# A change to a kernel

A Trainium2 kernel in raw Bass. Each change is traced through the code before it is run; then its result is given, and at the end why.

## The inputs

From the reference program:

~~~python
kernel_name = 'mk_xattn_seq_d1_seqx_r4_dbc7b7'
~~~

The reference program's inputs, by name, type and shape:

~~~text
x: float32 [16, 128, 320]
ctx_2048: float32 [16, 128, 512]
L0_xattn_to_q_w: float32 [320, 320]
L0_xattn_to_k_w: float32 [512, 320]
L0_xattn_to_v_w: float32 [512, 320]
L0_xattn_to_k_object_w: float32 [512, 320]
L0_xattn_to_v_object_w: float32 [512, 320]
L0_xattn_to_k_others_w: float32 [512, 320]
L0_xattn_to_v_others_w: float32 [512, 320]
L0_xattn_to_k_ip_w: float32 [512, 320]
L0_xattn_to_v_ip_w: float32 [512, 320]
L0_xattn_to_out_w: float32 [320, 320]
L0_xattn_to_out_b: float32 [320]
~~~

## The kernel

This version passes the check below. Parts that the changes do not touch are left out, as marked.

~~~python
from contextlib import ExitStack
import numpy as np
import concourse.bass as bass
from concourse import mybir
F32 = mybir.dt.float32
F32R = mybir.dt.float32r
BF16 = mybir.dt.bfloat16
ALU = mybir.AluOpType
ACT = mybir.ActivationFunctionType
AX_X = mybir.AxisListType.X
B, S, C, CA = 16, 128, 320, 512
H, HD = 20, 16
G = 4
N_TXT, N_OBJ, N_OTH = 77, 4, 4
N_IP = S - N_TXT - N_OBJ - N_OTH
N_BIG = N_TXT + N_IP
N_SML = N_OBJ
PAIRS = B // 2
T2 = 2 * S
SCALE = 1.0 / float(np.sqrt(HD))
KC = CA // 128
XC = [128, 128, C - 256]
HT = 4
NT = H // HT
SLOTS_Q = [0, 0, 0, 1, 1, 2]
SLOTS_K = [0, 1, 2, 0, 1, 0]
KS = 16 * len(SLOTS_Q)
HH = H // 2
MS = 3 * G
MR = MS * HH
OW = (G + 1) * HD
RELAY = 12 * 16
N_VDMA = 4 * 16
class Pair:
    def __init__(self, index, parity, use):
        self.i, self.par, self.use = index, parity, use
def pair(i):
    return Pair(i, i % 2, i // 2)
def build(nc, xT, xn, cM, cS, wq, wkt, wvt, wki, wvi, wko, wvo, wkh, wvh, wo, bo, ident_d, krow_d, ind_d, out):
    ctx = ExitStack()
    with ctx:
        def sb(name, shape, dt=F32):
            return ctx.enter_context(nc.sbuf_tensor(name, shape, dt))
        def ps(name, shape):
            return ctx.enter_context(nc.psum_tensor(name, shape, F32))
        def sem(name):
            return ctx.enter_context(nc.semaphore(name))
# ... lines 48 to 69 left out
        xb = cS_then_xb[:, :].rearrange("p (b n) -> p b n", b=2)
        qp = sb("qp", [128, 3, 3, T2], BF16)
        kp = sb("kp", [128, 3, 3, 2, S], BF16)
        ksm = sb("ksm", [128, 3, 3, B, 2 * N_SML], BF16)
        qr = sb("qr", [128, 3, T2])
        kr = sb("kr", [128, 3, 2, N_BIG])
        qst = [sb(f"qst{p}", [KS + MS, H, T2], BF16) for p in range(2)]
        kst = [sb(f"kst{p}", [KS + MS, H, T2], BF16) for p in range(2)]
        vbd = sb("vbd", [128, 2, 2, G + 1, C])
        vip = sb("vip", [2 * N_IP, C])
        vsm_then_os = sb("vsm_then_os", [128, 2 * C])
        vsm = vsm_then_os[0:B * N_SML, :].rearrange("p (g n) -> p g n", g=2)
        vs_dram = nc.dram_tensor("vs_dram", (PAIRS, 2, 2 * N_SML, C), F32, kind="Internal").ap()
# ... lines 83 to 85 left out
        mT = sb("mT", [MR, 2, 128], BF16)
        pT = wks_then_pT[:, :].rearrange("p (t j s) -> p t j s", t=NT, j=HT)
        rz = sb("rz", [128, 2, HT, G])
        og = wvs_then_og[:, :].rearrange("p (b h g d) -> p b h g d", b=2, h=H, g=G)
        os = vsm_then_os[:, :].rearrange("p (h y d) -> p h y d", h=H, y=2)
# ... lines 91 to 94 left out
        res = sb("res", [128, 2, C])
        ps_s = [ps(f"ps_s{k}", [128, HT, S]) for k in range(2)]
        ps_t = [ps(f"ps_t{k}", [128, HT, S]) for k in range(2)]
        ps_o = [ps(f"ps_o{k}", [128, 512]) for k in range(2)]
        ps_p = [ps(f"ps_p{k}", [128, 512]) for k in range(2)]
# ... lines 100 to 106 left out
        q_done, k_done, v_done = sem("q_done"), sem("k_done"), sem("v_done")
        q_hi, k_hi, q_rest, k_rest = sem("q_hi"), sem("k_hi"), sem("q_rest"), sem("k_rest")
        q_mid, k_mid, k_small = sem("q_mid"), sem("k_mid"), sem("k_small")
        q_parts, k_parts = sem("q_parts"), sem("k_parts")
        q_st = [sem(f"q_st{p}") for p in range(2)]
        k_st = [sem(f"k_st{p}") for p in range(2)]
        v_put, vip_out = sem("v_put"), sem("vip_out")
        v_in = [sem(f"v_in{p}") for p in range(2)]
# ... lines 115 to 124 left out
        @block.sync
        def _(sp):
            xn_v = xn.rearrange("(p b q) n -> p b q n", b=2, q=S)
            out_v = out.rearrange("(p b q) n -> p b q n", b=2, q=S)
            def addresses(i, *tensors):
                if not isinstance(i, int):
                    for t in tensors:
                        sp.snap(i * (t.size() // t.shape[0]) * 4)
            def load_x_turned(i, p):
                sp.dma_start(xT_sb[:, p, 0:2, :], xT[i, 0:256, :].rearrange("(k p) t -> p k t", p=128)).then_inc(x_in[p], 16)
                sp.dma_start(xT_sb[0:XC[2], p, 2, :], xT[i, 256:C, :]).then_inc(x_in[p], 16)
            def load_tokens(i, p):
                load_x_turned(i, p)
                sp.dma_start(cT_sb[:, p, :, :], cM[i].rearrange("(k p) t -> p k t", p=128)).then_inc(c_in[p], 16)
            def load_next(q):
                addresses(q.i, xT, cM)
                sp.wait_ge(v_done, 3 * (q.i - 1))
                load_tokens(q.i, q.par)
            def stack(q, parts, slots, to, parts_done, done):
                for c in range(2):
                    sp.wait_ge(parts_done, 2 * q.i + 1 + c)
                    for n, part in enumerate(slots):
                        rows = slice(16 * n, 16 * n + 16)
                        if c == 0:
                            sp.dma_start(to[q.par][rows, 0:16, :], parts[:, part, 0:2, :]).then_inc(done[q.par], 16)
                        else:
                            sp.dma_start(to[q.par][rows, 16:H, :], parts[0:XC[2], part, 2, :]).then_inc(done[q.par], 16)
            kp_v = kp[:, :, :, :, :].rearrange("p a c b t -> p a c (b t)")
            def stack_q(q):
                stack(q, qp, SLOTS_Q, qst, q_parts, q_st)
            def stack_k(q):
                sp.wait_ge(k_small, 2 * q.i + 1)
                stack(q, kp_v, SLOTS_K, kst, k_parts, k_st)
            def spread_v(q):
                for g in range(2):
                    k0 = N_BIG + g * N_SML
                    sp.dma_start(vbd[k0:k0 + N_SML, q.par, :, 2 + g, :],
                                 vs_dram[q.i, :, g * N_SML:(g + 1) * N_SML, :].rearrange("b t n -> t b n"))\
                      .then_inc(v_in[q.par], 16)
                sp.wait_ge(vip_out, q.i + 1)
                for b in range(2):
                    sp.dma_start(vbd[N_TXT:N_BIG, q.par, b, 1, :], vip[b * N_IP:(b + 1) * N_IP, :])\
                      .then_inc(v_in[q.par], 16)
            def load_x(a, b):
                sp.dma_start(xn_sb[:, b, :], xn_v[a, b]).then_inc(xn_in[b], 16)
            def store(a, b):
                sp.wait_ge(res_done, 2 * a + b + 1)
                sp.dma_start(out_v[a, b], res[:, b, :]).then_inc(stored[b], 16)
            def step(q, a, first=False):
                if a is not None:
                    if not first:
                        sp.wait_ge(xb_done, 2 * a - 1)
                    load_x(a, 0)
                if q is not None:
                    stack_k(q)
                    stack_q(q)
                if a is not None:
                    if not first:
                        store(a - 1, 1)
                        sp.wait_ge(xb_done, 2 * a)
                    load_x(a, 1)
                if q is not None:
                    if not (isinstance(q.i, int) and q.i < 2):
                        sp.wait_ge(pv_done, 2 * NT * (q.i - 1))
                    spread_v(q)
                if a is not None:
                    store(a, 0)
            sp.dma_start(cS_sb[:, :, :], cS.rearrange("(k p) t -> p k t", p=128)).then_inc(w_ks, 16)
            for g, wk in enumerate((wko, wkh)):
                sp.dma_start(wks_sb[:, g, :, :], wk.rearrange("(k p) n -> p k n", p=128)).then_inc(w_ks, 16)
            sp.dma_start(cT_sb[:, 0, :, :], cM[0].rearrange("(k p) t -> p k t", p=128)).then_inc(c_in[0], 16)
            for g, wk in enumerate((wkt, wki)):
                sp.dma_start(wk_sb[g][:, :, :], wk.rearrange("(k p) n -> p k n", p=128)).then_inc(w_k, 16)
            sp.dma_start(wq_sb[:, 0:2, :], wq[0:256, :].rearrange("(k p) n -> p k n", p=128)).then_inc(w_q, 16)
            sp.dma_start(wq_sb[0:XC[2], 2, :], wq[256:C, :]).then_inc(w_q, 16)
            load_x_turned(0, 0)
            for g, wv in enumerate((wvo, wvh)):
                sp.dma_start(wvs_sb[:, g, :, :], wv.rearrange("(k p) n -> p k n", p=128)).then_inc(w_vs, 16)
            for g, wv in enumerate((wvt, wvi)):
                sp.dma_start(wv_sb[g][:, :, :], wv.rearrange("(k p) n -> p k n", p=128)).then_inc(w_v, 16)
            sp.dma_start(ident[:, :], ident_d).then_inc(consts, 16)
# ... lines 206 to 211 left out
            sp.dma_start(wo_sb[:, 0:2, :], wo[0:256, :].rearrange("(k p) n -> p k n", p=128)).then_inc(w_o, 16)
            sp.dma_start(wo_sb[0:XC[2], 2, :], wo[256:C, :]).then_inc(w_o, 16)
            sp.wait_ge(casts, 3)
            for p in range(2):
                sp.dma_start(kst[p][KS:KS + MS, :, :], krow[:, :].rearrange("r (o t) -> r o t", o=1)
                             .to_broadcast([MS, H, T2])).then_inc(krow_in, 16)
            stack_k(pair(0))
# ... lines 219 to 226 left out
            load_next(pair(2))
            step(pair(1), 0, first=True)
            load_next(pair(3))
            step(pair(2), 1)
# ... lines 231 to 241 left out
        def _(pe):
            def passes(q, plain, halves, m):
                if isinstance(q.i, int) and q.i == 0:
                    return [plain]
                (s, t) = halves
                return [(s[0], t[0]), (s[0], t[1]), (s[1], t[0])]
            def q_chunk(q, to, c):
                w, pairs = XC[c], passes(q, (wq_sb, xT_sb[:, q.par, :, :]), (wq_h, [x[:, :, :] for x in xT_h]), None)
                n = 0
                for wt, xt in pairs:
                    for k in range(3):
                        mm = nc.tensor.matmul(to, wt[0:XC[k], k, c * 128:c * 128 + w], xt[0:XC[k], k, :],
                                              start=(n == 0), stop=(n == 3 * len(pairs) - 1))
                        n += 1
                return mm
            def project_q01(q):
                pe.wait_ge(k_rest, 2 * q.i + 1)
                if isinstance(q.i, int) and q.i == 0:
                    pe.wait_ge(w_q, 32)
                    pe.wait_ge(x_in[0], 32)
                else:
                    pe.wait_ge(x_lo, 2 * q.i)
                for c in range(2):
                    mm = q_chunk(q, ps_p[0][:, c * T2:(c + 1) * T2], c)
                mm.then_inc(q_done, 1)
            def project_q2(q):
                pe.wait_ge(k_rest, 2 * q.i + 2)
                q_chunk(q, ps_p[1][0:XC[2], 0:T2], 2).then_inc(q_done, 1)
            def k_chunk(q, bank, at, c):
                w = XC[c]
                view = ps_p[bank][0:w, at:at + T2].rearrange("p (b t) -> p b t", b=2)
                for g, (t0, n) in enumerate(((0, N_TXT), (N_TXT, N_IP))):
                    rhs = cT_sb[:, q.par, :, 2 * t0:2 * (t0 + n)].rearrange("p k (b t) -> p k b t", b=2)
                    for k in range(KC):
                        mm = nc.tensor.matmul(view[:, :, t0:t0 + n], wk_sb[g][:, k, c * 128:c * 128 + w],
                                              rhs[:, k, :, :], start=(k == 0), stop=(k == KC - 1))
                return mm
            def project_k01(q):
                pe.wait_ge(c_in[q.par], 16 * (q.use + 1))
                if not (isinstance(q.i, int) and q.i == 0):
                    pe.wait_ge(vip_out, q.i)
                k_chunk(q, 0, 0, 0)
                k_chunk(q, 0, T2, 1).then_inc(k_done, 1)
            def project_k2(q):
                if not (isinstance(q.i, int) and q.i == 0):
                    pe.wait_ge(v_put, 2 * q.i)
                k_chunk(q, 1, 0, 2).then_inc(k_done, 1)
            def project_v(q, n):
                if n < 2:
                    pe.wait_ge(q_rest, 2 * q.i + 1 + n)
                else:
                    pe.wait_ge(v_put, 2 * q.i + 1)
                if n == 0 and not (isinstance(q.i, int) and q.i == 0):
# ... lines 295 to 303 left out
                mm.then_inc(v_done, 1)
            def score_tile(a, b, t, fresh):
                n = 2 * a.i + b
                if t >= 2:
# ... lines 308 to 318 left out
            def turn_maxima(a, b):
                n = 2 * a.i + b
                pe.wait_ge(m_parts, n + 1)
                for half in range(2):
                    mm = nc.tensor.matmul(ps_s[1][0:MR, half, :], mp[:, half, :, :, :].rearrange("p a g h -> p (a g h)"),
                                          identb[:, :], start=True, stop=True)
                mm.then_inc(mt_done, 1)
            def exp_tile(a, b, t, fresh):
                n = 2 * a.i + b
                bank = t_bank(b, 1 + t)
# ... lines 329 to 341 left out
                mm.then_inc(t_done, 1)
            def value_tile(a, b, t, fresh):
                n = 2 * a.i + b
                bank = (n0(b) + t) % 2
# ... lines 346 to 356 left out
            def turn_heads(n, b):
                pe.wait_ge(t_exp, NT * n)
                pe.wait_ge(o_sum, n)
                flat = ps_t[t_bank(b, 0)][:, :, :].rearrange("p j t -> p (j t)")
                for c in range(3):
                    mm = nc.tensor.transpose(flat[0:XC[c], c * 128:(c + 1) * 128],
                                             on[:, 1 - b, c * 128:c * 128 + XC[c]], ident[:, :])
                mm.then_inc(ot_done, 1)
            def output(n, b, last=False):
                if not last:
                    pe.wait_ge(t_exp, NT * n + NT - 1)
                pe.wait_ge(ot_out, n)
                flat = ps_t[t_bank(b, NT + 1)][:, :, :].rearrange("p j t -> p (j t)")
                for c in range(3):
                    mm = nc.tensor.matmul(flat[:, 0:C], oT[0:XC[c], 1 - b, c, :], wo_sb[0:XC[c], c, :],
                                          start=(c == 0), stop=(c == 2))
                mm.then_inc(out_done, 1)
            def attend(a, b, fresh, nxt, nb):
                n = 2 * a.i + b
                if nxt is not None:
                    if nb == 0:
                        pe.wait_ge(q_st[nxt.par], RELAY * (nxt.use + 1))
                        pe.wait_ge(k_st[nxt.par], RELAY * (nxt.use + 1))
                    score_tile(nxt, nb, 0, False)
                    score_tile(nxt, nb, 1, False)
                for t in range(NT):
                    value_tile(a, b, t, fresh)
                    if t + 2 < NT:
                        exp_tile(a, b, t + 2, fresh)
                        if nxt is not None:
                            score_tile(nxt, nb, t + 2, False)
                if not fresh:
                    output(n, b)
                if nxt is not None:
                    turn_maxima(nxt, nb)
            def step(q, a, first=False):
                if q is not None:
                    project_k01(q)
                    project_k2(q)
                if not first:
                    turn_heads(2 * a.i, 0)
                exp_tile(a, 0, 0, first)
                if q is not None:
                    project_q01(q)
                exp_tile(a, 0, 1, first)
                if q is not None:
                    project_q2(q)
                attend(a, 0, first, a, 1)
                if q is not None:
                    project_v(q, 0)
                    project_v(q, 1)
                turn_heads(2 * a.i + 1, 1)
                if q is not None:
                    project_v(q, 2)
                for t in range(2):
                    exp_tile(a, 1, t, False)
                attend(a, 1, False, q, 0)
            pe.wait_ge(w_ks, 48)
            pe.wait_ge(casts, 1)
            small_k = ps_s[0][:, :, :].rearrange("p j t -> p (j t)")
            for g in range(2):
                for c in range(3):
                    w = XC[c]
                    view = small_k[0:w, c * 128:(c + 1) * 128].rearrange("p (b r) -> p b r", b=B)
                    rhs = cS_sb[:, :, g * B * N_SML:(g + 1) * B * N_SML].rearrange("p k (b t) -> p k b t", b=B)
# ... lines 422 to 441 left out
            pe.wait_ge(sm_vout, 2)
            pe.wait_ge(q_st[0], RELAY)
            pe.wait_ge(k_st[0], RELAY)
            for t in range(NT):
                score_tile(pair(0), 0, t, True)
# ... lines 447 to 452 left out
            pe.wait_ge(w_o, 32)
            step(pair(1), pair(0), first=True)
            with pe.Fori(0, (PAIRS - 2) // 2) as j:
                step(Pair(2 + 2 * j, 0, 1 + j), Pair(1 + 2 * j, 1, j))
# ... lines 457 to 461 left out
        def _(act):
            def q_high(q, c):
                act.wait_ge(q_done, 2 * q.i + 1 + c)
                if c == 0:
                    if not (isinstance(q.i, int) and q.i == 0):
                        act.wait_ge(q_st[1 - q.par], RELAY * (q.use + q.par))
                    nc.scalar.activation(qp[:, 0, 0:2, :].rearrange("p c t -> p (c t)"), ps_p[0][:, :],
                                         ACT.Copy).then_inc(q_hi, 1)
                else:
                    nc.scalar.activation(qp[0:XC[2], 0, 2, :], ps_p[1][0:XC[2], 0:T2], ACT.Copy).then_inc(q_hi, 1)
            def k_high(q, c):
                act.wait_ge(k_done, 2 * q.i + 1 + c)
                if c == 0:
                    if not (isinstance(q.i, int) and q.i == 0):
                        act.wait_ge(k_st[1 - q.par], RELAY * (q.use + q.par))
                    src = ps_p[0][:, :].rearrange("p (m t) -> p m t", t=S)
                    dst = kp[:, 0, 0:2, :, :].rearrange("p c b t -> p (c b) t")
                    nc.scalar.activation(dst[:, :, 0:N_BIG], src[:, :, 0:N_BIG], ACT.Copy).then_inc(k_hi, 1)
                    small = ksm[:, :, :, :, :].rearrange("p a c (i b) r -> p i (a c) b r", b=2)
                    nc.scalar.activation(kp[:, :, :, :, N_BIG:S].rearrange("p a c b r -> p (a c) b r"),
                                         small[:, q.i, :, :, :], ACT.Copy).then_inc(k_small, 2)
                else:
                    src = ps_p[1][0:XC[2], 0:T2].rearrange("p (m t) -> p m t", t=S)
                    nc.scalar.activation(kp[0:XC[2], 0, 2, :, 0:N_BIG], src[:, :, 0:N_BIG], ACT.Copy).then_inc(k_hi, 1)
            def q_middle(q, c):
                act.wait_ge(q_rest, 2 * q.i + 1 + c)
                rows, cs = (128, slice(0, 2)) if c == 0 else (XC[2], slice(2, 3))
                nc.scalar.activation(qp[0:rows, 1, cs, :], qr[0:rows, cs, :], ACT.Copy).then_inc(q_mid, 1)
            def k_middle(q, c):
                act.wait_ge(k_rest, 2 * q.i + 1 + c)
                rows, cs = (128, slice(0, 2)) if c == 0 else (XC[2], slice(2, 3))
                nc.scalar.activation(kp[0:rows, 1, cs, :, 0:N_BIG].rearrange("p c b t -> p (c b) t"),
                                     kr[0:rows, cs, :, :].rearrange("p c b t -> p (c b) t"), ACT.Copy).then_inc(k_mid, 1)
            def v_text(q, b):
                act.wait_ge(v_done, 3 * q.i + 1 + b)
                nc.scalar.activation(vbd[0:N_TXT, q.par, b, 0, :], ps_p[b][0:N_TXT, 0:C], ACT.Copy).then_inc(v_put, 1)
            def v_image(q):
                act.wait_ge(v_done, 3 * q.i + 3)
                if not (isinstance(q.i, int) and q.i == 0):
                    act.wait_ge(v_in[1 - q.par], N_VDMA * (q.use + q.par))
                nc.scalar.activation(vip[:, :], ps_p[0][0:2 * N_IP, 0:C], ACT.Copy).then_inc(vip_out, 1)
            def heads_out(n, b):
                act.wait_ge(ot_done, n)
                flat = ps_t[t_bank(b, 0)][:, :, :].rearrange("p j t -> p (j t)")
                dst = oT[:, 1 - b, :, :].rearrange("p c t -> p (c t)")
                nc.scalar.activation(dst[:, 0:256], flat[:, 0:256], ACT.Copy)
                nc.scalar.activation(dst[0:XC[2], 256:384], flat[0:XC[2], 256:384], ACT.Copy).then_inc(ot_out, 1)
            def maxima_out(a, b):
                n = 2 * a.i + b
                act.wait_ge(mt_done, n + 1)
                if not (first_pair(a) and b == 0):
                    act.wait_ge(m_st, 16 * n)
                nc.scalar.activation(mT[:, :, :], ps_s[1][0:MR, 0:2, :], ACT.Copy).then_inc(mt_out, 1)
                act.wait_ge(mt_out, n + 1)
                act.dma_start(qst[a.par][KS:KS + MS, :, b * S:(b + 1) * S],
                              mT[:, :, :].rearrange("p f q -> p (f q)")).then_inc(m_st, 16)
            def exponentials(a, b, t, fresh):
                n = 2 * a.i + b
                bank = t_bank(b, 1 + t)
                act.wait_ge(t_done, NT * n + t + 1)
                if not fresh:
                    act.wait_ge(pv_done, NT * (n - 1) + t + 1)
                nc.scalar.activation(pT[:, t, :, :], ps_t[bank][:, :, :], ACT.Exp, scale=SCALE)\
                  .then_inc(t_exp, 1)
            def high_halves(q):
                act.wait_ge(x_in[q.par], 32 * (q.use + 1))
                act.wait_ge(q_done, 2 * q.i)
                nc.scalar.activation(xT_h[0][:, 0:2, :], xT_sb[:, q.par, 0:2, :], ACT.Copy).then_inc(x_hi, 1)
                nc.scalar.activation(xT_h[0][0:XC[2], 2, :], xT_sb[0:XC[2], q.par, 2, :], ACT.Copy).then_inc(x_hi, 1)
            def high_context(q):
                act.wait_ge(c_in[q.par], 16 * (q.use + 1))
                act.wait_ge(v_done, 3 * q.i)
                nc.scalar.activation(cT_h[0][:, :, :], cT_sb[:, q.par, :, :], ACT.Copy).then_inc(c_hi, 1)
            def attend(a, b, fresh, nxt, nb):
                for t in range(2, NT):
                    exponentials(a, b, t, fresh)
                if nxt is not None:
                    maxima_out(nxt, nb)
            def step(q, a, first=False):
                if q is not None:
                    high_halves(q)
                    high_context(q)
                    k_high(q, 0)
                    k_middle(q, 0)
                    k_high(q, 1)
                if not first:
                    heads_out(2 * a.i, 0)
                if q is not None:
                    k_middle(q, 1)
                exponentials(a, 0, 0, first)
                if q is not None:
                    q_high(q, 0)
                exponentials(a, 0, 1, first)
                if q is not None:
                    q_middle(q, 0)
                    q_high(q, 1)
                    q_middle(q, 1)
                attend(a, 0, first, a, 1)
                if q is not None:
                    v_text(q, 0)
                    v_text(q, 1)
                heads_out(2 * a.i + 1, 1)
                exponentials(a, 1, 0, False)
                if q is not None:
                    v_image(q)
                exponentials(a, 1, 1, False)
                attend(a, 1, False, q, 0)
            act.wait_ge(sm_k, 1)
            small_k = ps_s[0][:, :, :].rearrange("p j t -> p (j t)")
            nc.scalar.activation(ksm[:, 0, :, :, :].rearrange("p c b r -> p (c b r)"), small_k[:, 0:384],
                                 ACT.Copy).then_inc(sm_hi, 1)
            act.wait_ge(sm_parts, 1)
            k_high(pair(0), 0)
            k_middle(pair(0), 0)
            k_high(pair(0), 1)
            k_middle(pair(0), 1)
            q_high(pair(0), 0)
            q_middle(pair(0), 0)
            q_high(pair(0), 1)
            q_middle(pair(0), 1)
            for g in range(2):
                act.wait_ge(sm_v, g + 1)
# ... lines 584 to 589 left out
            nc.scalar.activation(wq_h[0][:, 0:2, :], wq_sb[:, 0:2, :], ACT.Copy).then_inc(w_hi, 1)
            nc.scalar.activation(wq_h[0][0:XC[2], 2, :], wq_sb[0:XC[2], 2, :], ACT.Copy).then_inc(w_hi, 1)
            for g in range(2):
                nc.scalar.activation(wv_h[g][0][:, :, :], wv_sb[g][:, :, :], ACT.Copy).then_inc(w_hi, 1)
            step(pair(1), pair(0), first=True)
            with act.Fori(0, (PAIRS - 2) // 2) as j:
                step(Pair(2 + 2 * j, 0, 1 + j), Pair(1 + 2 * j, 1, j))
# ... lines 597 to 600 left out
        def _(dve):
            def q_low(q, c):
                dve.wait_ge(q_hi, 2 * q.i + 1 + c)
                if not (isinstance(q.i, int) and q.i == 0):
                    dve.wait_ge(q_parts, 2 * q.i)
                if c == 0:
                    nc.vector.tensor_tensor(qr[:, 0:2, :].rearrange("p c t -> p (c t)"), ps_p[0][:, :],
                                            qp[:, 0, 0:2, :].rearrange("p c t -> p (c t)"), ALU.subtract).then_inc(q_rest, 1)
                else:
                    nc.vector.tensor_tensor(qr[0:XC[2], 2, :], ps_p[1][0:XC[2], 0:T2], qp[0:XC[2], 0, 2, :],
                                            ALU.subtract).then_inc(q_rest, 1)
            def k_low(q, c):
                dve.wait_ge(k_hi, 2 * q.i + 1 + c)
                if not (isinstance(q.i, int) and q.i == 0):
                    dve.wait_ge(k_parts, 2 * q.i)
                if c == 0:
                    src = ps_p[0][:, :].rearrange("p (m t) -> p m t", t=S)
                    hi = kp[:, 0, 0:2, :, :].rearrange("p c b t -> p (c b) t")
                    dst = kr[:, 0:2, :, :].rearrange("p c b t -> p (c b) t")
                    nc.vector.tensor_tensor(dst, src[:, :, 0:N_BIG], hi[:, :, 0:N_BIG], ALU.subtract).then_inc(k_rest, 1)
                else:
                    src = ps_p[1][0:XC[2], 0:T2].rearrange("p (m t) -> p m t", t=S)
                    nc.vector.tensor_tensor(kr[0:XC[2], 2, :, :], src[:, :, 0:N_BIG], kp[0:XC[2], 0, 2, :, 0:N_BIG],
                                            ALU.subtract).then_inc(k_rest, 1)
            def maxima(a, b, t, fresh):
                n = 2 * a.i + b
                dve.wait_ge(s_done, NT * n + t + 1)
                if t == 0 and not fresh:
                    dve.wait_ge(m_parts, n)
                src, hs = ps_s[t % 2], slice(t * HT, (t + 1) * HT)
                nc.vector.tensor_reduce(nm[:, hs, 0:1], src[:, :, 0:N_TXT], AX_X, ALU.max, negate=True)
                nc.vector.tensor_reduce(nm[:, hs, 1:2], src[:, :, N_TXT:N_BIG], AX_X, ALU.max, negate=True)
                nc.vector.tensor_reduce(nm[:, hs, 2:4], src[:, :, N_BIG:S].rearrange("p j (g t) -> p j g t", g=2),
                                        AX_X, ALU.max, negate=True).then_inc(s_max, 1)
            def split_maxima(a, b, link):
                n = 2 * a.i + b
                nm_v = nm[:, :, :].rearrange("p (h f) g -> p f g h", f=2)
                if link == 0:
                    dve.wait_ge(s_max, NT * (n + 1))
                    nc.vector.tensor_copy(mp[:, :, 0, :, :], nm_v).then_inc(m_chain, 1)
                elif link == 1:
                    dve.wait_ge(m_chain, 3 * n + 1)
                    nc.vector.tensor_tensor(nmr[:, :, :, :], nm_v, mp[:, :, 0, :, :], ALU.subtract).then_inc(m_chain, 1)
                elif link == 2:
                    dve.wait_ge(m_chain, 3 * n + 2)
                    nc.vector.tensor_copy(mp[:, :, 1, :, :], nmr[:, :, :, :]).then_inc(m_chain, 1)
                else:
                    dve.wait_ge(m_chain, 3 * n + 3)
                    nc.vector.tensor_tensor(mp[:, :, 2, :, :], nmr[:, :, :, :], mp[:, :, 1, :, :], ALU.subtract).then_inc(m_parts, 1)
            def heads_of(bank):
                return ps_o[bank][:, 0:HT * OW].rearrange("p (j w) -> p j w", w=OW)
            def invert(a, b, t):
                n = 2 * a.i + b
                bank = (n0(b) + t) % 2
                dve.wait_ge(pv_done, NT * n + t + 1)
                nc.vector.reciprocal(rz[:, bank, :, :], heads_of(bank)[:, :, G * HD:G * HD + G]).then_inc(z_inv, 1)
            def normalise(a, b, t, fresh):
                n = 2 * a.i + b
                bank = (n0(b) + t) % 2
                if t == 0 and not fresh and not (first_pair(a) and b == 1):
                    dve.wait_ge(o_sum, n - 1)
                dve.wait_ge(z_inv, NT * n + t + 1)
                nc.vector.tensor_tensor(og[:, b, t * HT:(t + 1) * HT, :, :].rearrange("p j g d -> p (j g) d"),
                                        heads_of(bank)[:, :, 0:G * HD].rearrange("p j (g d) -> p j g d", g=G),
                                        rz[:, bank, :, :].rearrange("p j (g o) -> p j g o", o=1).to_broadcast([128, HT, G, HD]),
                                        ALU.mult).then_inc(o_norm, 1)
            def result(n, b):
                dve.wait_ge(out_done, n)
                dve.wait_ge(xb_done, n)
                flat = ps_t[t_bank(b, NT + 1)][:, :, :].rearrange("p j t -> p (j t)")
                nc.vector.tensor_tensor(res[:, 1 - b, :], flat[:, 0:C], xb[:, 1 - b, :], ALU.add).then_inc(res_done, 1)
            def attend(a, b, fresh, nxt, nb):
                if nxt is not None:
                    maxima(nxt, nb, 0, False)
                for t in range(NT):
                    ahead = nxt is not None and t + 1 < NT
                    if ahead:
                        maxima(nxt, nb, t + 1, False)
                    tail = nxt is not None and t >= NT - 2
                    if tail:
                        split_maxima(nxt, nb, 2 * (t - NT + 2))
                    invert(a, b, t)
                    if tail:
                        split_maxima(nxt, nb, 2 * (t - NT + 2) + 1)
                    normalise(a, b, t, fresh)
                if not fresh:
                    if b == 1 and not first_pair(a):
                        dve.wait_ge(stored[0], 16 * a.i)
                    if b == 0 and not second_pair(a):
                        dve.wait_ge(stored[1], 16 * (a.i - 1))
                    result(2 * a.i + b, b)
            def step(q, a, first=False):
                if q is not None:
                    for c in range(2):
                        k_low(q, c)
                    for c in range(2):
                        q_low(q, c)
                attend(a, 0, first, a, 1)
                attend(a, 1, False, q, 0)
            small_k = ps_s[0][:, :, :].rearrange("p j t -> p (j t)")
            nc.vector.memset(small_k, 0.0).then_inc(casts, 1)
            dve.wait_ge(sm_hi, 1)
            nc.vector.tensor_tensor(ksr.rearrange("p c b r -> p (c b r)"), small_k[:, 0:384],
                                    ksm[:, 0, :, :, :].rearrange("p c b r -> p (c b r)"), ALU.subtract).then_inc(sm_rest, 1)
            for c in range(2):
                k_low(pair(0), c)
            for c in range(2):
                q_low(pair(0), c)
            dve.wait_ge(consts, 48)
            nc.vector.tensor_copy(identb[:, :], ident[:, :]).then_inc(casts, 1)
            nc.vector.tensor_copy(krow[:, :], krow_f[:, :]).then_inc(casts, 1)
            for t in range(NT):
                maxima(pair(0), 0, t, True)
            for link in range(4):
                split_maxima(pair(0), 0, link)
            dve.wait_ge(w_hi, 4)
            nc.vector.tensor_tensor(wq_h[1][:, 0:2, :], wq_sb[:, 0:2, :], wq_h[0][:, 0:2, :].bitcast(F32),
                                    ALU.subtract).then_inc(w_lo, 1)
            nc.vector.tensor_tensor(wq_h[1][0:XC[2], 2, :], wq_sb[0:XC[2], 2, :], wq_h[0][0:XC[2], 2, :].bitcast(F32),
                                    ALU.subtract).then_inc(w_lo, 1)
            for g in range(2):
                nc.vector.tensor_tensor(wv_h[g][1][:, :, :], wv_sb[g][:, :, :], wv_h[g][0][:, :, :].bitcast(F32),
                                        ALU.subtract).then_inc(w_lo, 1)
            step(pair(1), pair(0), first=True)
            step(pair(2), pair(1))
            step(pair(3), pair(2))
            with dve.Fori(0, (PAIRS - 4) // 2) as j:
                step(Pair(4 + 2 * j, 0, 2 + j), Pair(3 + 2 * j, 1, 1 + j))
                step(Pair(5 + 2 * j, 1, 2 + j), Pair(4 + 2 * j, 0, 2 + j))
            step(None, pair(PAIRS - 1))
            dve.wait_ge(stored[1], 16 * (PAIRS - 1))
            result(B, 0)
        @block.gpsimd
        def _(pool):
            def sum_groups(n, b):
                pool.wait_ge(o_norm, NT * (n + 1))
                g_v = og[:, b, :, :, :].rearrange("p h (x y) d -> p h x (y d)", x=2)
                s_v = os[:, :, :, :].rearrange("p h y d -> p h (y d)")
                nc.gpsimd.tensor_tensor(s_v, g_v[:, :, 0, :], g_v[:, :, 1, :], ALU.add).then_inc(o_half, 1)
                pool.wait_ge(o_half, n + 1)
                nc.gpsimd.tensor_tensor(on[:, b, :].rearrange("p (h d) -> p h d", d=HD), os[:, :, 0, :], os[:, :, 1, :],
                                        ALU.add).then_inc(o_sum, 1)
            def add_bias(a, b):
                pool.wait_ge(xn_in[b], 16 * (a + 1))
                nc.gpsimd.tensor_tensor(xb[:, b, :], xn_sb[:, b, :], bias[:, :], ALU.add).then_inc(xb_done, 1)
            def q_split(q):
                for c in range(2):
                    rows, cs = (128, slice(0, 2)) if c == 0 else (XC[2], slice(2, 3))
                    pool.wait_ge(q_mid, 2 * q.i + 1 + c)
                    nc.gpsimd.tensor_tensor(qp[0:rows, 2, cs, :], qr[0:rows, cs, :], qp[0:rows, 1, cs, :],
                                            ALU.subtract).then_inc(q_parts, 1)
            def k_split(q):
                for c in range(2):
                    rows, cs = (128, slice(0, 2)) if c == 0 else (XC[2], slice(2, 3))
                    def view(x):
                        return x.rearrange("p c b t -> p (c b) t")
                    rest = view(kr[0:rows, cs, :, :])
                    mid = view(kp[0:rows, 1, cs, :, 0:N_BIG])
                    pool.wait_ge(k_mid, 2 * q.i + 1 + c)
                    nc.gpsimd.tensor_tensor(view(kp[0:rows, 2, cs, :, 0:N_BIG]), rest, mid, ALU.subtract).then_inc(k_parts, 1)
            def low_halves(q):
                for c in range(2):
                    rows, cs = (128, slice(0, 2)) if c == 0 else (XC[2], slice(2, 3))
                    pool.wait_ge(x_hi, 2 * q.i - 1 + c)
                    nc.gpsimd.tensor_tensor(xT_h[1][0:rows, cs, :], xT_sb[0:rows, q.par, cs, :],
                                            xT_h[0][0:rows, cs, :].bitcast(F32), ALU.subtract).then_inc(x_lo, 1)
            def low_context(q):
                pool.wait_ge(c_hi, q.i)
                nc.gpsimd.tensor_tensor(cT_h[1][:, :, :], cT_sb[:, q.par, :, :], cT_h[0][:, :, :].bitcast(F32),
                                        ALU.subtract).then_inc(c_lo, 1)
            def finish(a, b):
                n = 2 * a.i + b - 1
                if not (first_pair(a) or (second_pair(a) and b == 0)):
                    pool.wait_ge(ot_done, n - 1)
                    pool.wait_ge(res_done, n - 1)
                sum_groups(n, 1 - b)
                add_bias(a.i - (1 - b), 1 - b)
            def step(q, a, first=False):
                if not first:
                    finish(a, 0)
                if q is not None:
                    low_halves(q)
                    k_split(q)
                    low_context(q)
                    q_split(q)
                finish(a, 1)
            nc.gpsimd.memset(vbd[:, :, :, 0:G, :].rearrange("p q b g n -> p (q b) (g n)"), 0.0).then_inc(zeros, 1)
            pool.wait_ge(sm_rest, 1)
            nc.gpsimd.tensor_copy(ksm[:, 1, :, :, :], ksr).then_inc(sm_mid, 1)
            pool.wait_ge(sm_mid, 1)
            nc.gpsimd.tensor_tensor(ksm[:, 2, :, :, :], ksr, ksm[:, 1, :, :, :], ALU.subtract).then_inc(sm_parts, 1)
            k_split(pair(0))
            q_split(pair(0))
            pool.wait_ge(consts, 48)
            pool.wait_ge(sm_dram, 32)
            step(pair(1), pair(0), first=True)
            step(pair(2), pair(1))
            step(pair(3), pair(2))
            with pool.Fori(0, (PAIRS - 4) // 2) as j:
                step(Pair(4 + 2 * j, 0, 2 + j), Pair(3 + 2 * j, 1, 1 + j))
                step(Pair(5 + 2 * j, 1, 2 + j), Pair(4 + 2 * j, 0, 2 + j))
            step(None, pair(PAIRS - 1))
            pool.wait_ge(ot_done, B - 2)
            sum_groups(B - 1, 1)
            pool.wait_ge(res_done, B - 2)
            add_bias(PAIRS - 1, 1)
def t_bank(b, position):
    return (b * (NT + 2) + position) % 2
def n0(b):
    return b * NT
def first_pair(a):
    return isinstance(a.i, int) and a.i == 0
def second_pair(a):
    return isinstance(a.i, int) and a.i == 1
def kernel(**inputs):
# ... lines 816 to 847 left out
    for name, a in arrays.items():
        args.append(nc.dram_tensor("in_" + name, a.shape, F32, kind="ExternalInput").ap())
    out = nc.dram_tensor("out_0", (B * S, C), F32, kind="ExternalOutput").ap()
# ... lines 851 to 854 left out
~~~

## The check

Each version is built for the chip and then run in the instruction-level simulator with its race detector on. The run must end, and the outputs must be finite and agree with the reference within bounds. A version can fail by a data race, a semaphore race, a deadlock, NaN or inf, wrong values, a read of memory that it has not written, or a refusal by the build. The simulator fills memory that was never written with NaN and refuses most reads of bytes that still belong to an earlier tile.

## Change 1, to the kernel above

~~~diff
--- before.py
+++ after.py
@@ -140,21 +140,22 @@
                 addresses(q.i, xT, cM)
                 sp.wait_ge(v_done, 3 * (q.i - 1))
                 load_tokens(q.i, q.par)
-            def stack(q, parts, slots, to, parts_done, done):
+            def stack(q, parts, slots, to, part_done, done):
                 for c in range(2):
-                    sp.wait_ge(parts_done, 2 * q.i + 1 + c)
-                    for n, part in enumerate(slots):
-                        rows = slice(16 * n, 16 * n + 16)
-                        if c == 0:
-                            sp.dma_start(to[q.par][rows, 0:16, :], parts[:, part, 0:2, :]).then_inc(done[q.par], 16)
-                        else:
-                            sp.dma_start(to[q.par][rows, 16:H, :], parts[0:XC[2], part, 2, :]).then_inc(done[q.par], 16)
+                    for part in range(3):
+                        sp.wait_ge(part_done[part], 2 * q.i + 1 + c)
+                        for n in [n for n in range(len(slots)) if slots[n] == part]:
+                            rows = slice(16 * n, 16 * n + 16)
+                            if c == 0:
+                                sp.dma_start(to[q.par][rows, 0:16, :], parts[:, part, 0:2, :]).then_inc(done[q.par], 16)
+                            else:
+                                sp.dma_start(to[q.par][rows, 16:H, :], parts[0:XC[2], part, 2, :]).then_inc(done[q.par], 16)
             kp_v = kp[:, :, :, :, :].rearrange("p a c b t -> p a c (b t)")
             def stack_q(q):
-                stack(q, qp, SLOTS_Q, qst, q_parts, q_st)
+                stack(q, qp, SLOTS_Q, qst, (q_hi, q_mid, q_parts), q_st)
             def stack_k(q):
                 sp.wait_ge(k_small, 2 * q.i + 1)
-                stack(q, kp_v, SLOTS_K, kst, k_parts, k_st)
+                stack(q, kp_v, SLOTS_K, kst, (k_hi, k_mid, k_parts), k_st)
             def spread_v(q):
                 for g in range(2):
                     k0 = N_BIG + g * N_SML
@@ -532,9 +533,11 @@
                 act.wait_ge(c_in[q.par], 16 * (q.use + 1))
                 act.wait_ge(v_done, 3 * q.i)
                 nc.scalar.activation(cT_h[0][:, :, :], cT_sb[:, q.par, :, :], ACT.Copy).then_inc(c_hi, 1)
-            def attend(a, b, fresh, nxt, nb):
+            def attend(a, b, fresh, nxt, nb, middle=None):
                 for t in range(2, NT):
                     exponentials(a, b, t, fresh)
+                if middle is not None:
+                    q_middle(middle, 1)
                 if nxt is not None:
                     maxima_out(nxt, nb)
             def step(q, a, first=False):
@@ -555,8 +558,7 @@
                 if q is not None:
                     q_middle(q, 0)
                     q_high(q, 1)
-                    q_middle(q, 1)
-                attend(a, 0, first, a, 1)
+                attend(a, 0, first, a, 1, q)
                 if q is not None:
                     v_text(q, 0)
                     v_text(q, 1)
@@ -630,6 +632,8 @@
                 src, hs = ps_s[t % 2], slice(t * HT, (t + 1) * HT)
                 nc.vector.tensor_reduce(nm[:, hs, 0:1], src[:, :, 0:N_TXT], AX_X, ALU.max, negate=True)
                 nc.vector.tensor_reduce(nm[:, hs, 1:2], src[:, :, N_TXT:N_BIG], AX_X, ALU.max, negate=True)
+            def maxima_small(t):
+                src, hs = ps_s[t % 2], slice(t * HT, (t + 1) * HT)
                 nc.vector.tensor_reduce(nm[:, hs, 2:4], src[:, :, N_BIG:S].rearrange("p j (g t) -> p j g t", g=2),
                                         AX_X, ALU.max, negate=True).then_inc(s_max, 1)
             def split_maxima(a, b, link):
@@ -669,9 +673,10 @@
                 dve.wait_ge(xb_done, n)
                 flat = ps_t[t_bank(b, NT + 1)][:, :, :].rearrange("p j t -> p (j t)")
                 nc.vector.tensor_tensor(res[:, 1 - b, :], flat[:, 0:C], xb[:, 1 - b, :], ALU.add).then_inc(res_done, 1)
-            def attend(a, b, fresh, nxt, nb):
+            def attend(a, b, fresh, nxt, nb, low=None):
                 if nxt is not None:
                     maxima(nxt, nb, 0, False)
+                    maxima_small(0)
                 for t in range(NT):
                     ahead = nxt is not None and t + 1 < NT
                     if ahead:
@@ -680,9 +685,13 @@
                     if tail:
                         split_maxima(nxt, nb, 2 * (t - NT + 2))
                     invert(a, b, t)
+                    if ahead:
+                        maxima_small(t + 1)
                     if tail:
                         split_maxima(nxt, nb, 2 * (t - NT + 2) + 1)
                     normalise(a, b, t, fresh)
+                if low is not None:
+                    q_low(low, 1)
                 if not fresh:
                     if b == 1 and not first_pair(a):
                         dve.wait_ge(stored[0], 16 * a.i)
@@ -693,9 +702,8 @@
                 if q is not None:
                     for c in range(2):
                         k_low(q, c)
-                    for c in range(2):
-                        q_low(q, c)
-                attend(a, 0, first, a, 1)
+                    q_low(q, 0)
+                attend(a, 0, first, a, 1, q)
                 attend(a, 1, False, q, 0)
             small_k = ps_s[0][:, :, :].rearrange("p j t -> p (j t)")
             nc.vector.memset(small_k, 0.0).then_inc(casts, 1)
@@ -711,6 +719,7 @@
             nc.vector.tensor_copy(krow[:, :], krow_f[:, :]).then_inc(casts, 1)
             for t in range(NT):
                 maxima(pair(0), 0, t, True)
+                maxima_small(t)
             for link in range(4):
                 split_maxima(pair(0), 0, link)
             dve.wait_ge(w_hi, 4)
@@ -743,12 +752,11 @@
             def add_bias(a, b):
                 pool.wait_ge(xn_in[b], 16 * (a + 1))
                 nc.gpsimd.tensor_tensor(xb[:, b, :], xn_sb[:, b, :], bias[:, :], ALU.add).then_inc(xb_done, 1)
-            def q_split(q):
-                for c in range(2):
-                    rows, cs = (128, slice(0, 2)) if c == 0 else (XC[2], slice(2, 3))
-                    pool.wait_ge(q_mid, 2 * q.i + 1 + c)
-                    nc.gpsimd.tensor_tensor(qp[0:rows, 2, cs, :], qr[0:rows, cs, :], qp[0:rows, 1, cs, :],
-                                            ALU.subtract).then_inc(q_parts, 1)
+            def q_split(q, c):
+                rows, cs = (128, slice(0, 2)) if c == 0 else (XC[2], slice(2, 3))
+                pool.wait_ge(q_mid, 2 * q.i + 1 + c)
+                nc.gpsimd.tensor_tensor(qp[0:rows, 2, cs, :], qr[0:rows, cs, :], qp[0:rows, 1, cs, :],
+                                        ALU.subtract).then_inc(q_parts, 1)
             def k_split(q):
                 for c in range(2):
                     rows, cs = (128, slice(0, 2)) if c == 0 else (XC[2], slice(2, 3))
@@ -768,12 +776,14 @@
                 pool.wait_ge(c_hi, q.i)
                 nc.gpsimd.tensor_tensor(cT_h[1][:, :, :], cT_sb[:, q.par, :, :], cT_h[0][:, :, :].bitcast(F32),
                                         ALU.subtract).then_inc(c_lo, 1)
-            def finish(a, b):
+            def finish(a, b, q=None):
                 n = 2 * a.i + b - 1
                 if not (first_pair(a) or (second_pair(a) and b == 0)):
                     pool.wait_ge(ot_done, n - 1)
                     pool.wait_ge(res_done, n - 1)
                 sum_groups(n, 1 - b)
+                if q is not None:
+                    q_split(q, 1)
                 add_bias(a.i - (1 - b), 1 - b)
             def step(q, a, first=False):
                 if not first:
@@ -782,15 +792,16 @@
                     low_halves(q)
                     k_split(q)
                     low_context(q)
-                    q_split(q)
-                finish(a, 1)
+                    q_split(q, 0)
+                finish(a, 1, q)
             nc.gpsimd.memset(vbd[:, :, :, 0:G, :].rearrange("p q b g n -> p (q b) (g n)"), 0.0).then_inc(zeros, 1)
             pool.wait_ge(sm_rest, 1)
             nc.gpsimd.tensor_copy(ksm[:, 1, :, :, :], ksr).then_inc(sm_mid, 1)
             pool.wait_ge(sm_mid, 1)
             nc.gpsimd.tensor_tensor(ksm[:, 2, :, :, :], ksr, ksm[:, 1, :, :, :], ALU.subtract).then_inc(sm_parts, 1)
             k_split(pair(0))
-            q_split(pair(0))
+            for c in range(2):
+                q_split(pair(0), c)
             pool.wait_ge(consts, 48)
             pool.wait_ge(sm_dram, 32)
             step(pair(1), pair(0), first=True)
~~~

### Trace

1. The diff, hunk by hunk.
   - SP `stack`: one wait per part on `(q_hi, q_mid, q_parts)` or `(k_hi, k_mid, k_parts)`; the DMAs are regrouped by part.
   - ACT `attend`: new `middle`; `q_middle(q, 1)` moves behind exponentials 2 to 4.
   - ACT `step`: `q_middle(q, 1)` leaves the middle of the step.
   - DVE `maxima`: the third reduce, into `nm[:, hs, 2:4]` with the `s_max` increment, becomes `maxima_small(t)`.
   - DVE `attend`: `maxima_small(0)` follows `maxima(.., 0)`; `maxima_small(t + 1)` follows `invert(a, b, t)`; `q_low(low, 1)` follows the tile loop.
   - DVE `step` and prologue: only `q_low(q, 0)` is early; the prologue calls `maxima_small(t)` after each `maxima`.
   - Pool: `q_split(q, c)`; c = 1 moves into `finish(a, 1, q)` between `sum_groups` and `add_bias`.

2. SP `stack`: do the regrouped DMAs read finished bytes, and is the count kept? SLOTS_Q `[0,0,0,1,1,2]` gives n = 0,1,2 for part 0, n = 3,4 for part 1 and n = 5 for part 2. That is 6 DMAs per c and 12 in all, so 192 = `RELAY`. SLOTS_K gives n = 0,3,5, then 1,4, then 2, again 12. Part 0 is written by `q_high`/`k_high` with `.then_inc(q_hi, 1)` and `.then_inc(k_hi, 1)`. Part 1 is written by the `middle` functions with `q_mid`/`k_mid`, and part 2 by Pool with `q_parts`/`k_parts`. Each increment rides on the writer, and the wait is 2i+1+c: 1 then 2 for pair 0, 5 then 6 for pair 2, 15 then 16 for pair 7. The small columns of `kp` are covered by `sp.wait_ge(k_small, 2 * q.i + 1)`, met by an increment of 2.

3. Can the next pair overwrite `qp` or `kp` under those DMAs? `q_high(q, 0)` waits `q_st[1 - q.par], RELAY * (q.use + q.par)`. For pair 2 that is `q_st[1]` at 192, all of pair 1's twelve DMAs. The Trainium skill's DMA page says that only the full sixteen of a DMA means its data has landed; 192 is the sum of all the DMAs on that semaphore up to there, so no later DMA fills it. The `kp` side has the same wait on `k_st`. Closed.

4. ACT, DVE and Pool ring for c = 1: does the moved `q_middle(q, 1)` wait in a circle? It needs `q_rest` 2i+2, from `q_low(q, 1)` after DVE's loop over `(a, 0)`. That loop needs `pv_done` for tiles 0 to 4, hence the `exponentials` of tiles 2 to 4, which precede `q_middle` on ACT. `q_low(q, 1)` needs `q_hi` 2i+2, from `q_high(q, 1)` before `attend`, and `q_parts` 2i from the previous pair. Pool's `q_split(q, 1)` stands behind `sum_groups(2a, 0)`, which needs `o_norm` NT(2a+1), given by that same DVE loop. Should DVE's loop end, this ring closes without a cycle.

5. `ps_p[1]` and `qr`: does the late `q_low(q, 1)` lose its source? `project_v(q, 1)` waits `q_rest` 2i+2, which is that instruction's own increment, and it comes after PE's `attend(a, 0)`. `qr` is rewritten only after `q_parts` 2i of the earlier pair, which Pool's `q_split` raises on its read. Closed.

6. Prologue of `maxima_small`: for t = 0 to 4, `maxima(pair(0), 0, t, True)` and `maxima_small(t)` run in turn, so `s_max` reaches 5. `split_maxima(pair(0), 0, 0)` has n = 0 and waits `s_max, NT * (n + 1)` = 5. It is met by five earlier instructions of the same queue, so this part runs.

7. First `attend` on DVE: `step(pair(1), pair(0), first=True)` calls `attend(pair(0), 0, True, pair(0), 1, pair(1))`, so for the maxima n = 1 and NT = 5. Values of `s_max` in program order:
   - Before the loop: `maxima(.., 0)`, `maxima_small(0)`; `s_max` = 6.
   - t = 0: `maxima(.., 1)`, `invert` 0, `maxima_small(1)`, `normalise` 0; 7.
   - t = 1: `maxima(.., 2)`, `invert` 1, `maxima_small(2)`, `normalise` 1; 8.
   - t = 2: `maxima(.., 3)`, `invert` 2, `maxima_small(3)`, `normalise` 2; 9.
   - t = 3: `maxima(.., 4)`, then `tail` is true since 3 >= NT - 2, so `split_maxima(nxt, nb, 0)` comes before `invert` 3 and before `maxima_small(4)`.

8. Is link 0's wait met by then? It is `dve.wait_ge(s_max, NT * (n + 1))` = 10. Only 9 increments precede it. The tenth is `maxima_small(4)`, placed after `invert(a, b, 3)` and therefore behind this wait in the same instruction stream. The Trainium skill's PSUM page calls the VectorE queue strict FIFO, so a later reduce cannot pass the wait. In the kernel before the change, the increment was inside `maxima(.., 4)`, ahead of link 0.

9. Could another increment of `s_max` rescue it? The only printed `.then_inc(s_max, 1)` is the one in `maxima_small`, and its calls are those traced. Lines of `score_tile`, `exp_tile` and `value_tile` are partly left out; they belong to PE, whose scores feed `s_done`. An extra PE increment of `s_max` would also have broken the exact count of reductions before the change, and nothing printed suggests one. DVE stays at 9 against 10.

10. Who follows DVE into the stop? `invert` 3 never runs, so `o_norm` stays at 3 and Pool's `sum_groups(0, 0)` waits for 5 for ever. `q_low(pair(1), 1)` never runs, so ACT stops at `q_middle(pair(1), 1)` for `q_rest` 4. SP stops at `q_mid` 4 in `stack_q(pair(1))`. `m_parts` never reaches 2, so `turn_maxima(pair(0), 1)` on PE stops too. No engine holds the missing increment except DVE itself.

11. Weighing. The regrouped stacks and the moved c = 1 chain close. The fault is the placing of `maxima_small(t + 1)` behind link 0 of `split_maxima`: a wait for 10 whose tenth increment stands behind it on DVE. It is independent of timing and falls in the first `attend`, before any output is stored. The expected outcome is a deadlock.

Verdict before the run: it deadlocks (chance of passing: 2 in 100).

### Result

The version deadlocked.

~~~text
DeadlockException: Deadlock detected!
simulate(): machine quiescent with 31 timeline(s) still parked — deadlock:
  core 0 I-166: parked on SemWait { wait: SyncWait { sync_type: semaphore, id: 130, ant_name: Some("q_mid"), wait_mode: sem_ge_imm, wait_value: Some(4), wait_reg: None }, receive_overhead_ns: 0 }
  core 0 I-1877: parked on SemWait { wait: SyncWait { sync_type: semaphore, id: 128, ant_name: Some("q_rest"), wait_mode: sem_ge_imm, wait_value: Some(4), wait_reg: None }, receive_overhead_ns: 8 }
  core 0 I-2367: parked on SemWait { wait: SyncWait { sync_type: semaphore, id: 144, ant_name: Some("s_max"), wait_mode: sem_ge_imm, wait_value: Some(10), wait_reg: None }, receive_overhead_ns: 7 }
[cut]
~~~

## Trying a fix

Steps 7 and 8 found this fault: I-2367 parked on `s_max` 10 is link 0 of `split_maxima`; `q_rest` 4 and `q_mid` 4 are step 10's followers; the rest is cut. A repair must put `maxima_small(4)` before link 0; moving link 0 keeps `invert` ahead of every deferred reduce.

~~~diff
--- before.py
+++ after.py
@@ -683,10 +683,9 @@
                         maxima(nxt, nb, t + 1, False)
                     tail = nxt is not None and t >= NT - 2
-                    if tail:
-                        split_maxima(nxt, nb, 2 * (t - NT + 2))
                     invert(a, b, t)
                     if ahead:
                         maxima_small(t + 1)
                     if tail:
+                        split_maxima(nxt, nb, 2 * (t - NT + 2))
                         split_maxima(nxt, nb, 2 * (t - NT + 2) + 1)
                     normalise(a, b, t, fresh)
~~~

At t = 3 the tenth `s_max` increment now precedes link 0, and links 0 to 3 keep their order and `m_chain` waits. `invert` 3 and 4 need only PE value tiles, which stand before `turn_maxima`, so no printed cycle appears. All counts stay the same. The remaining risk is a race in the regrouped stacks or the late c = 1 chain that the deadlock hid; the printed waits appear to cover both, so passing is likely. Chance of passing: 90 in 100.

The patched version passed the check.

The run confirms that the tenth increment ahead of link 0 ends the deadlock, though no chip ran the patched version. The patch cures the fault and keeps the deferred reduces. It gives up `invert` between links 0 and 1 and between links 2 and 3; link 2 also moves behind `invert` 4, which the count did not need. Placing `maxima_small(4)` before link 0 would also mend the order. The try's claim that `invert` 3 and 4 need only PE value tiles, which stand before `turn_maxima`, rested partly on left-out waits in `value_tile` and `exp_tile`; the pass bears out that no cycle arises. The change's other hunks passed together and were not tested singly.

## Why change 1 failed

A wait is met only by increments already made or still able to issue, and an increment placed behind the wait on the same in-order queue is neither. Here both stand in DVE's one instruction stream, in the order of the code. Before the change, the increment sat inside `maxima`, called ahead of link 0. A chip would hang too: the Trainium skill's hang page names unsatisfiable semaphore waits as a cause.

The trace in hindsight. The forecast of a deadlock was right, by the real cause. Steps 7 and 8 decided it, and both hold.

Step 10's stops for ACT and SP appear in the message, though it does not name their engines; the match is likely.

Step 9 rested partly on left-out PE lines; the parked `s_max` wait shows that no other increment arrived in time. The patched version keeps the regrouped stacks and the moved c = 1 work, so the check accepts what steps 2 to 5 closed. No second fault showed.

To carry over. When an instruction that carries a semaphore increment is moved later on an in-order queue, count, for every wait on that semaphore in the same stream, the increments issued before it and those that other engines can make without it, above all in the last loop trips where extra calls are interleaved.
